# A change to a kernel

A Trainium2 kernel in raw Bass. Each change is traced through the code before it is run; then its result is given, and at the end why.

## The reference

~~~python
import numpy as np
import jax
import jax.numpy as jnp
def _softmax(x, axis=-1):
    return jax.nn.softmax(x, axis=axis)
def _gelu(x):
    return jax.nn.gelu(x, approximate=True)
def _silu(x):
    return jax.nn.silu(x)
def _sigmoid(x):
    return jax.nn.sigmoid(x)
def _layernorm(x, axis=-1, eps=1e-5):
    m = jnp.mean(x, axis=axis, keepdims=True)
    v = jnp.var(x, axis=axis, keepdims=True)
    return (x - m) / jnp.sqrt(v + eps)
def _scatter_add(tgt, idx, src, axis=0):
    return tgt.at[idx].add(src)
def _segment_sum(src, seg, n):
    return jax.ops.segment_sum(src, seg, n)
kernel_name = 'mk_adj_resnorm_d4_adj_128_d11013'
def setup_inputs(seed: int = 0):
    np.random.seed(seed)
    _w = jnp.asarray
    def _rec_inputs():
        import jax
        import jax.numpy as jnp
        _gk = jax.random.key(seed)
        x = -0.000929 + 1 * jax.random.normal(jax.random.fold_in(_gk, 1), (8192, 128), jnp.float32)
        _a = jax.random.bernoulli(jax.random.fold_in(_gk, 2), 0.00195312, (8192, 8192))
        _a = jnp.logical_or(_a, jnp.swapaxes(_a, -1, -2))
        _a = jnp.logical_or(_a, jnp.eye(8192, dtype=bool))
        adj = _a.astype(jnp.int32)
        return x, adj
    x, adj = _rec_inputs()
    def _L0_gnn_setup():
        import jax
        import jax.numpy as jnp
        import numpy as np
        from jax import lax
        N = 8192
        F = 128
        CHUNK = 64
        key = jax.random.key(seed)
        kx, ka = jax.random.split(key)
        X = jax.random.normal(kx, (N, F), dtype=jnp.float32)
        adj = jax.random.randint(ka, (N, N), 0, 2, dtype=jnp.int32)
        return {'X': X, 'adj': adj}
    _L0_gnn_all = _L0_gnn_setup()
    _L0_gnn_in = {k: v for k, v in _L0_gnn_all.items() if k in ()}
    del _L0_gnn_all
    def _L1_gnn_setup():
        import jax, jax.numpy as jnp
        import numpy as np
        N = 8192
        IN = 128
        OUT = 128
        THR = 0.0001
        ALPHA = 0.2
        NEG = -1000000000.0
        key = jax.random.key(seed)
        k1, k2, k3, k4 = jax.random.split(key, 4)
        inp = jax.random.normal(k1, (N, IN), jnp.float32)
        W = jax.random.normal(k2, (IN, OUT), jnp.float32) * (1.414 * np.sqrt(2.0 / (IN + OUT)))
        a = jax.random.normal(k3, (2 * OUT, 1), jnp.float32) * (1.414 * np.sqrt(2.0 / (2 * OUT + 1)))
        adj = jax.random.randint(k4, (N, N), 0, 2, jnp.int32)
        return {'input': inp, 'W': W, 'a': a, 'adj': adj, 'M': N}
    _L1_gnn_all = _L1_gnn_setup()
    _L1_gnn_in = {k: v for k, v in _L1_gnn_all.items() if k in ('W', 'a', )}
    del _L1_gnn_all
    def _L2_gnn_setup():
        import jax, jax.numpy as jnp
        import numpy as np
        N = 8192
        IN_F = 128
        OUT_F = 128
        ALPHA = 0.2
        NEG_FILL = -9000000000000000.0
        key = jax.random.key(seed)
        k_adj, k_h, k_w, k_a = jax.random.split(key, 4)
        adj = jax.random.randint(k_adj, (N, N), 0, 2, dtype=jnp.int32)
        h = jax.random.normal(k_h, (N, IN_F), dtype=jnp.float32)
        W = jax.random.normal(k_w, (IN_F, OUT_F), dtype=jnp.float32) * (2.0 / (IN_F + OUT_F)) ** 0.5
        a = jax.random.normal(k_a, (2 * OUT_F, 1), dtype=jnp.float32) * (2.0 / (2 * OUT_F + 1)) ** 0.5
        return {'adj': adj, 'h': h, 'W': W, 'a': a}
    _L2_gnn_all = _L2_gnn_setup()
    _L2_gnn_in = {k: v for k, v in _L2_gnn_all.items() if k in ('W', 'a', )}
    del _L2_gnn_all
    def _L3_gnn_setup():
        import jax, jax.numpy as jnp
        import numpy as np
        NEG_INF = -1000000000.0
        key = jax.random.key(seed)
        k1, k2, k3, k4 = jax.random.split(key, 4)
        N, Fin, Fout = (8192, 128, 128)
        h = jax.random.normal(k1, (N, Fin), dtype=jnp.float32)
        adj = jax.random.randint(k2, (N, N), 0, 2, dtype=jnp.int32)
        W = jax.random.normal(k3, (Fin, Fout), dtype=jnp.float32) * (1.0 / np.sqrt(Fin))
        a = jax.random.normal(k4, (2 * Fout,), dtype=jnp.float32) * (1.0 / np.sqrt(2 * Fout))
        return {'h': h, 'adj': adj, 'W': W, 'a': a}
    _L3_gnn_all = _L3_gnn_setup()
    _L3_gnn_in = {k: v for k, v in _L3_gnn_all.items() if k in ('W', 'a', )}
    del _L3_gnn_all
    return {
        "x": x,
        "adj": adj,
        "L1_gnn_W": _L1_gnn_in["W"],
        "L1_gnn_a": _L1_gnn_in["a"],
        "L2_gnn_W": _L2_gnn_in["W"],
        "L2_gnn_a": _L2_gnn_in["a"],
        "L3_gnn_W": _L3_gnn_in["W"],
        "L3_gnn_a": _L3_gnn_in["a"],
    }
def reference(x, adj, L1_gnn_W, L1_gnn_a, L2_gnn_W, L2_gnn_a, L3_gnn_W, L3_gnn_a):
    import jax
    import jax.numpy as jnp
    def _L0_gnn_ref(X, adj):
        import jax
        import jax.numpy as jnp
        import numpy as np
        from jax import lax
        N = 8192
        F = 128
        CHUNK = 64
        neg = jnp.finfo(X.dtype).min
        mask = adj != 0
        n, f = X.shape
        def body(_, mrows):
            vals = jnp.max(jnp.where(mrows[:, :, None], X[None, :, :], neg), axis=1)
            has_nbr = jnp.any(mrows, axis=1)
            return (None, jnp.where(has_nbr[:, None], vals, jnp.zeros((), X.dtype)))
        _, out = lax.scan(body, None, mask.reshape(n // CHUNK, CHUNK, n))
        return out.reshape(n, f)
    def _L1_gnn_ref(input, W, a, adj, M):
        import jax, jax.numpy as jnp
        import numpy as np
        N = 8192
        IN = 128
        OUT = 128
        THR = 0.0001
        ALPHA = 0.2
        NEG = -1000000000.0
        h = input @ W
        a_src = a[:OUT, 0]
        a_dst = a[OUT:, 0]
        e = jax.nn.leaky_relu((h[:M] @ a_src)[:, None] + (h @ a_dst)[None, :], negative_slope=ALPHA)
        valid = (adj[:M] > 0) & (h.sum(axis=1) != 0)[None, :]
        att = jax.nn.softmax(jnp.where(valid, e, NEG), axis=1)
        att = jnp.where(valid, att, 0.0)
        L = valid.sum(axis=1).astype(h.dtype)
        top = att.max(axis=1)
        attention = jnp.where(att >= THR, att, 0.0) * L[:, None]
        attention = jnp.where((top > THR)[:, None], attention, 0.0)
        h_prime = attention @ h
        return jax.nn.elu(h[:M] + h_prime)
    def _L2_gnn_ref(adj, h, W, a):
        import jax, jax.numpy as jnp
        import numpy as np
        N = 8192
        IN_F = 128
        OUT_F = 128
        ALPHA = 0.2
        NEG_FILL = -9000000000000000.0
        Wh = h @ W
        Wh1 = Wh @ a[:OUT_F, :]
        Wh2 = Wh @ a[OUT_F:, :]
        e = jax.nn.leaky_relu(Wh1 + Wh2.T, ALPHA)
        attention = jnp.where(adj > 0, e, jnp.float32(NEG_FILL))
        attention = jax.nn.softmax(attention, axis=1)
        h_prime = attention @ Wh
        return jax.nn.elu(h_prime)
    def _L3_gnn_ref(h, adj, W, a):
        import jax, jax.numpy as jnp
        import numpy as np
        NEG_INF = -1000000000.0
        Fout = W.shape[1]
        Wh = h @ W
        a1, a2 = (a[:Fout], a[Fout:])
        s_key = Wh @ a1
        s_qry = Wh @ a2
        e = jax.nn.leaky_relu(s_qry[:, None] + s_key[None, :], negative_slope=0.2)
        scores = jnp.where(adj > 0, e, jnp.float32(NEG_INF))
        attention = jax.nn.softmax(scores, axis=1)
        h_prime = attention @ Wh
        return jax.nn.elu(h_prime)
    x = _layernorm(x + _L0_gnn_ref(x, adj), axis=-1)
    x = _layernorm(x + _L1_gnn_ref(x, L1_gnn_W, L1_gnn_a, adj, 8192), axis=-1)
    x = _layernorm(x + _L2_gnn_ref(adj, x, L2_gnn_W, L2_gnn_a), axis=-1)
    x = _layernorm(x + _L3_gnn_ref(x, adj, L3_gnn_W, L3_gnn_a), axis=-1)
    return x
_drawn_inputs = setup_inputs
def setup_inputs(seed=0):
    import zlib
    import numpy as np
    out = dict(_drawn_inputs(seed))
    spreads = {}
    factors = {}
    for name, (base, spread) in spreads.items():
        noise = np.random.default_rng([zlib.crc32(name.encode()), seed]).standard_normal(out[name].shape)
        drawn = base * np.exp(spread * noise) if base else spread * noise
        out[name] = jnp.asarray(drawn.astype(out[name].dtype))
    for name, factor in factors.items():
        out[name] = (out[name] * factor).astype(out[name].dtype)
    return out
~~~

## The kernel

This version passes the check below. Parts that the changes do not touch are left out, as marked.

~~~python
from contextlib import ExitStack
import concourse.bass as bass
from concourse import mybir
F32 = mybir.dt.float32
BF16 = mybir.dt.bfloat16
FP8 = mybir.dt.float8e4
I32 = mybir.dt.int32
U32 = mybir.dt.uint32
U8 = mybir.dt.uint8
U16 = mybir.dt.uint16
ALU = mybir.AluOpType
ACT = mybir.ActivationFunctionType
AXX = mybir.AxisListType.X
P = 128
N = 8192
F = 128
T = N // P
WORD = 16
WPG = P // WORD
# ... lines 20 to 25 stand in the diff
SIZES = (12, 3, 2, 2, 5)
GROUPS = len(SIZES)
FIRST = [sum(SIZES[:g]) for g in range(GROUPS)]
SURE = 2
HALF = SLOTS // 2
LATER = 2
SRT = (SLOTS + 7) // 8 * 8
CI = 512
NC = N // CI
# ... lines 35 to 63 left out
def hold(eng, sem, value):
    eng.wait_ge(sem, value)
    if not isinstance(value, int):
        eng.sem_inc(SPARE[0], 1)
# ... lines 68 to 82 left out
class Steps:
    def __init__(self, eng, sem, base=0):
        self.eng, self.sem, self.base, self.n = eng, sem, base, 0
    def did(self, ins):
        self.n += 1
        ins.then_inc(self.sem, 1)
    def settle(self):
        if self.base + self.n > 0:
            self.eng.wait_ge(self.sem, self.base + self.n)
    def do(self, ins):
        self.did(ins)
        self.settle()
class Tally:
    def __init__(self, eng, sem, start=0):
        self.eng, self.sem, self.n = eng, sem, 0
# ... lines 98 to 102 left out
    def did(self, ins):
        self.n += 1
        ins.then_inc(self.sem, 1)
    def settle(self):
        n, self.n = self.n, 0
        self.wait(n)
    def do(self, ins):
# ... lines 110 to 116 stand in the diff
        adjb = sb("adjb", [P, PIECES, PW], I32)
        stage = sb("stage", [P, 2, T, CI], FP8)
        lone = sb("lone", [P, 2, 2, CI], FP8)
        top = sb("top", [P, 2, CI], F32)
        merged = sb("merged", [P, CI], F32)
# ... lines 122 to 136 stand in the diff
        missed = sb("missed", [P, 1], F32)
        missed_all = sb("missed_all", [P, 1], F32)
        flag = sb("flag", [P, 1], I32)
        ones = sb("ones", [P, 1], BF16)
        tp = [ctx.enter_context(nc.psum_tensor(f"tp{i}", [P, TRB, P], BF16)) for i in range(2)]
        tally = ctx.enter_context(nc.psum_tensor("tally", [P, T, COLS], F32))
        first_ps = ctx.enter_context(nc.psum_tensor("first_ps", [P, 2, CI], F32))
        sums = ctx.enter_context(nc.psum_tensor("sums", [P, 2, CI], F32))
        cnt, code_ps, before = tally[:, :, COLS - 1], tally[:, :, 0:WPG], tally[:, :, WPG:COLS - 1]
        turned_ps = tp[1][:, :, :].rearrange("p a b -> p (a b)").bitcast(F32)
        need_ps = tp[1][0:1, 0, 0:8].bitcast(F32)
        high = keys[:, 0:NW]
        low_half = adjb[:, :, :].bitcast(BF16).rearrange("p h (n two) -> p h n two", two=2)[:, :, :, 0]
        x_in = sem("x_in")
        x_copied = sem("x_copied")
        split = sem("split")
        low_ready = sem("low_ready")
        low_in = sem("low_in")
        adj_in = [sem(f"adj_in{h}") for h in range(PIECES)]
        transposed = sem("transposed")
# ... lines 157 to 162 stand in the diff
        need_made = sem("need_made")
        need_summed = sem("need_summed")
        need_in = sem("need_in")
        sums_ready = sem("sums_ready")
# ... lines 167 to 173 left out
        idx_ready = sem("idx_ready")
# ... lines 175 to 195 left out
        def _(sp):
            sp.dma_start(nm[:, :, :], x.rearrange("(t p) f -> p t f", p=P)).then_inc(x_in, 16)
            for h in range(PIECES):
                sp.dma_start(adjb[:, h, :], adj[0:P, h * PW:(h + 1) * PW]).then_inc(adj_in[h], 16)
            with sp.Fori(1, T) as t:
                for h in range(PIECES):
                    hold(sp, transposed, (t - 1) * 8 + (h + 1) * HT)
                    sp.dma_start(adjb[:, h, :], adj[bass.ds(t * P, P), h * PW:(h + 1) * PW]).then_inc(adj_in[h], 16)
            sp.wait_ge(flag_ready, 1)
            more = sp.value_load(flag[0:1, 0:1], min_val=0, max_val=1)
            with sp.If(more != 0):
                with sp.Fori(0, T) as t:
                    hold(sp, fb_adj_used, t + 1)
                    sp.dma_start(fb_rows, adj[bass.ds(t * P, P), :]).then_inc(fb_adj, 16)
                    with sp.Fori(0, N // FJ) as s:
                        hold(sp, fb_step, (t * (N // FJ) + s) * 3 + 1)
                        sp.dma_start(
                            xb, x[bass.ds(s * FJ, FJ), :].rearrange("j f -> (j f)").partition_broadcast(P),
# ... lines 214 to 222 stand in the diff
            extra = Tally(pool, low_in, 16)
            pool.sem_inc(blanked, 1)
            for free in (upper_free, lower_free, rest_free):
                pool.sem_inc(free, 1)
            def gather(k, first, number, done):
                for s in range(first, first + number):
                    pool.indirect_dma_start(ring[:, s, :], None, x_ext,
                                            bass.IndirectOffsetOnAxis(ap=idx[:, k, s:s + 1], axis=0)).then_inc(done, 16)
# ... lines 231 to 234 left out
            def tile(t, k, paced=True):
# ... lines 236 to 252 left out
                for g in range(SURE, GROUPS):
                    rows = pool.value_load(need_i[0:1, k, g - SURE:g - SURE + 1], min_val=0, max_val=P)
                    with pool.If(rows != 0):
                        gather(k, FIRST[g], SIZES[g], low_in)
                        pool.reg_add(extra.reg, extra.reg, 16 * SIZES[g])
                    with pool.If(rows == 0):
                        nc.gpsimd.memset(ring[:, FIRST[g]:FIRST[g] + SIZES[g], :], -BIG).then_inc(blanked, 1)
# ... lines 260 to 265 left out
            report()
            pool.wait_ge(missed_ready, 1)
            nc.gpsimd.partition_all_reduce(missed_all[:, :], missed[:, :], P, bass.bass_isa.ReduceOp.max).then_inc(missed_shared, 1)
# ... lines 269 to 278 stand in the diff
                            if quad > 0:
                                act.wait_ge(stage_out[q], quad * STORES * 16)
                        hold(act, transposed, t * 8 + e + 1)
# ... lines 282 to 309 left out
        def _(pe):
# ... lines 311 to 319 left out
            def rows_in_need(s, k, turns):
                hold(pe, evacuated, (s + 2) * 8 + 2 if turns else T * 8 + 2)
                hold(pe, need_made, s + 1)
                nc.tensor.matmul(need_ps, ones[:, :], need[:, k % 2, :], start=True, stop=True).then_inc(need_summed, 1)
# ... lines 324 to 344 left out
            def phase(t, q, k, turns=True, needs=True, quad=None, tops=True):
                for e in range(8):
# ... lines 347 to 375 left out
                    if turns and e >= 2:
# ... lines 377 to 381 left out
                        if e == 7:
                            last.then_inc(counted, 1)
# ... lines 384 to 395 left out
        def _(dve):
            dve.sem_inc(sums_used, 1)
            dve.sem_inc(cnt_used, 1)
            steps = Steps(dve, dve_step)
            side = Steps(dve, side_step)
# ... lines 401 to 406 stand in the diff
                nc.vector.tensor_copy(xs[:, k, :, :], nm[:, :, :]).then_inc(split, 1)
                dve.wait_ge(split, 2 * k + 1)
                if k < 2:
                    nc.vector.tensor_tensor(out=nm[:, :, :], in0=nm[:, :, :], in1=xs[:, k, :, :], op=ALU.subtract).then_inc(split, 1)
                    dve.wait_ge(split, 2 * k + 2)
            dve.wait_ge(low_in, 16)
            def pair(p, n):
                hold(dve, sums_ready, p + 1)
                if n == 0:
                    nc.vector.tensor_copy(top[:, :, :], sums[:, :, :]).then_inc(sums_used, 1)
                else:
                    nc.vector.tensor_tensor(out=top[:, :, :], in0=top[:, :, :], in1=sums[:, :, :], op=ALU.max).then_inc(sums_used, 1)
# ... lines 419 to 426 left out
            def merge(quad):
                hold(dve, sums_used, (quad + 1) * (T // 2) + 1)
                nc.vector.tensor_tensor(out=merged[:, :], in0=top[:, 0, :], in1=top[:, 1, :], op=ALU.max).then_inc(top_merged, 1)
# ... lines 430 to 433 left out
            def phase(t, k, extracts=True, finishes=True, quad=None, tops=True):
# ... lines 435 to 438 left out
                def bits(ap):
                    return ap.bitcast(I32)
# ... lines 441 to 444 left out
                by_group = lambda ap: ap.rearrange("p (g w) -> p g w", w=WPG)
                if tops:
                    merge(quad - 1)
                if finishes:
                    hold(dve, gathered, (old + 1) * 16 * SIZES[0])
# ... lines 450 to 457 stand in the diff
                step(0)
                if tops:
                    take_top(quad - 1)
# ... lines 461 to 475 stand in the diff
                    side.settle()
                    nc.vector.tensor_tensor(out=by_group(x), in0=code_ps, in1=by_group(high), op=ALU.subtract).then_inc(cnt_used, 1)
                if finishes:
                    into(old, 0, 2).then_inc(lower_free, 1)
                if extracts:
                    hold(dve, cnt_used, s + 2)
                    steps.do(nc.vector.tensor_scalar(bits(high), bits(x), EXPONENT, None, ALU.bitwise_and))
                    steps.did(nc.vector.tensor_tensor(out=x, in0=x, in1=high, op=ALU.subtract))
                step(2)
                if extracts:
                    steps.settle()
                    steps.did(nc.vector.tensor_tensor(out=bits(x), in0=bits(x), in1=code_no[:, :], op=ALU.bitwise_or))
                    side.did(nc.vector.tensor_tensor(out=bits(high), in0=bits(high), in1=code_no[:, :], op=ALU.bitwise_or))
# ... lines 489 to 521 left out
                if extracts:
                    side.settle()
                    steps.settle()
                    steps.did(nc.vector.max(out=srt[:, 0:8], in_=keys[:, :]))
                step(5)
                for r in range(1, SRT // 8):
                    if extracts:
                        steps.settle()
                        steps.did(nc.vector.match_replace(out=keys[:, :], in_to_replace=srt[:, 8 * r - 8:8 * r], in_values=keys[:, :], imm_value=0.0))
                        steps.settle()
                        steps.did(nc.vector.max(out=srt[:, 8 * r:8 * r + 8], in_=keys[:, :]))
# ... lines 533 to 549 stand in the diff
                phase(TC + k, k, quad=0, tops=False)
            for quad in range(2, NC):
                for k in range(TC):
                    phase(quad * TC + k, k, quad=quad - 1)
            for k in range(TC):
                phase(T + k, k, extracts=k < 1, finishes=k < 3, quad=NC - 1)
            dve.wait_ge(lower_free, T + 1)
            dve.wait_ge(rest_free, T + 1)
            merge(NC - 1)
# ... lines 559 to 569 stand in the diff
            dve.wait_ge(flag_ready, 1)
            for q in range(2):
                dve.wait_ge(stage_out[q], NC // 2 * STORES * 16)
            more = dve.value_load(flag[0:1, 0:1], min_val=0, max_val=1)
            with dve.If(more != 0):
                dve.sem_inc(fb_adj_used, 1)
                dve.sem_inc(fb_step, 1)
                chunks = N // FJ
                with dve.Fori(0, T) as t:
                    hold(dve, fb_adj, (t + 1) * 16)
                    nc.vector.tensor_scalar(lim, fb_rows, 0.0, 2.0, ALU.not_equal, ALU.mult).then_inc(nm_done, 1)
                    hold(dve, nm_done, t * 3 + 1)
                    nc.vector.tensor_scalar(lim, lim, -1.0, BIG, ALU.add, ALU.mult).then_inc(nm_done, 1)
                    nc.vector.memset(ring[:, 0, :], -BIG).then_inc(nm_done, 1)
                    hold(dve, nm_done, t * 3 + 3)
                    with dve.Fori(0, chunks) as s:
                        n = (t * chunks + s) * 3 + 1
                        hold(dve, fb_x, (t * chunks + s + 1) * 16)
                        nc.vector.tensor_tensor(
                            out=tmp.rearrange("p (j f) -> p j f", f=F), in0=xb.rearrange("p (j f) -> p j f", f=F),
                            in1=lim[:, bass.ds(s * FJ, FJ)].unsqueeze(2).to_broadcast([P, FJ, F]), op=ALU.min).then_inc(fb_step, 1)
                        hold(dve, fb_step, n + 1)
                        nc.vector.tensor_reduce(ring[:, 1, :], tmp.rearrange("p (j f) -> p f j", f=F), axis=AXX, op=ALU.max).then_inc(fb_step, 1)
# ... lines 593 to 595 left out
                    nc.vector.tensor_copy(nm[:, bass.ds(t, 1), :].rearrange("p o f -> p (o f)"), ring[:, 0, :]).then_inc(fb_adj_used, 1)
                    hold(dve, fb_adj_used, t + 2)
def first_norm(nc, x, X, deg, has, stats):
    with ExitStack() as ctx:
        sem = SEMS[0]
# ... lines 601 to 608 left out
        def _(dve):
# ... lines 610 to 614 left out
            for t in range(T):
                nc.vector.bn_stats(bn[:, t, :], X[:, t, :]).then_inc(bn_done, 1)
            dve.wait_ge(bn_done, T)
            for t in range(T):
                nc.vector.bn_aggr(stats[:, t, :], bn[:, t, :]).then_inc(ag_done, 1)
            dve.wait_ge(ag_done, T)
def attention_layer(nc, layer, W, a_src, a_dst, mask_t, X, has, stats, rstd, ident, lastrow, nhd, dest, out=None):
    cut, fresh = layer == 1, layer <= 2
    with ExitStack() as ctx:
        sb = lambda n, s, d: ctx.enter_context(nc.sbuf_tensor(f"{n}_{layer}", s, d))
        names = [0]
        def sem(n):
            names[0] += 1
            return SEMS[0](f"{n}_{layer}")
# ... lines 629 to 665 left out
        with ExitStack() as pctx:
# ... lines 667 to 688 left out
            def _(pool):
                pool.wait_ge(dm_sb, 1)
                nc.gpsimd.partition_all_reduce(D[:, 0:1 + cut], dm[:, 0:1 + cut], P, bass.bass_isa.ReduceOp.max).then_inc(d_all, 1)
            @block.tensor
            def _(pe):
                def weights():
                    pe.wait_ge(w_in, 48)
                    nc.tensor.transpose(banks[4][:, 0:P], Wn[:, :], ident[:, :]).then_inc(wt_ps, 1)
# ... lines 697 to 726 left out
            def _(act):
                nc.scalar.preload_act_table_set(LN_EXP)
                if fresh:
                    act.wait_ge(eps_made, 1)
                    nc.scalar.activation(rstd[:, :], stats[:, :, 1], ACT.Ln, bias=epsc[:, 0:1]).then_inc(rstd_made, 1)
                    act.wait_ge(rstd_made, 1)
                    nc.scalar.activation(rstd[:, :], rstd[:, :], ACT.Exp, scale=-0.5).then_inc(rstd_made, 1)
# ... lines 734 to 737 left out
                nc.scalar.activation(E[:, :], sdh[:, :, 1], ACT.Exp, bias=nb[:, 0:1], scale=0.8).then_inc(egb, 1)
                nc.scalar.activation(G[:, :], sdh[:, :, 1], ACT.Exp, bias=nb[:, 1:2], scale=0.2).then_inc(egb, 1)
                if cut:
                    nc.scalar.activation(B[:, :], sdh[:, :, 1], ACT.Exp, bias=nb[:, 2:3]).then_inc(egb, 1)
                    nc.scalar.activation(qcol[:, :], zcol[:, :], ACT.Exp, scale=-0.8).then_inc(egb, 1)
            @block.vector
            def _(dve):
# ... lines 745 to 750 left out
                if fresh:
                    dve.wait_ge(rstd_made, 2)
                    for g in range(T // NORM):
# ... lines 754 to 756 left out
                        nc.vector.tensor_tensor(out=X[:, at, :], in0=X[:, at, :], in1=wide(rstd[:, at]), op=ALU.mult).then_inc(x_ready, 1)
# ... lines 758 to 779 left out
                nc.vector.tensor_reduce(dm[:, 0:1], sdh[:, :, 1], axis=AXX, op=ALU.max).then_inc(dm_sb, 1)
# ... lines 781 to 888 left out
        def _(sp):
            def store(c):
                hold(sp, x_normed, (c + 1) * TC)
                col = bass.ds(c * TC, TC)
                sp.dma_start(out.rearrange("(t p) f -> p t f", p=P)[:, col, :], X[:, col, :]).then_inc(out_written, 16)
# ... lines 894 to 904 left out
        if cut:
            @block.gpsimd
            def _(pool):
                chain_steps = Tally(pool, chain)
                def next_parts(c):
                    nc.gpsimd.tensor_copy(now[:, :, :], colparts[:, bass.ds(c * TC, TC), :]).then_inc(now_made, 1)
                def next_rowq(c):
                    nc.gpsimd.tensor_copy(rowq[:, :, :], qz[:, bass.ds(c * TC, TC), :]).then_inc(rowq_made, 1)
                next_rowq(0)
                next_parts(0)
                def chunk(c, b):
# ... lines 916 to 925 left out
                    nc.gpsimd.tensor_copy(xt[:, :], XT[:, bass.ds(c * CI, CI)]).then_inc(xt_made, 1)
# ... lines 927 to 929 left out
        else:
            @block.gpsimd
            def _(pool):
                def load(c, b):
                    pool.dma_start(nhc[0:1, b, :], nhd[:, bass.ds(c * CI, CI)]).then_inc(nh_in[b], 16)
# ... lines 935 to 941 left out
        def _(pe):
            def row_terms(c):
                if cut and (not isinstance(c, int) or c > 0):
                    hold(pe, th_done, c)
                nc.tensor.matmul(row_bank[:, :], Urep[:, :], XT[:, bass.ds(c * CI, CI)], start=True, stop=True).then_inc(z_ps, 1)
# ... lines 947 to 1049 left out
        def _(act):
# ... lines 1051 to 1057 left out
            def spread(c):
                hold(act, mv_made, (c + 1) * TC)
                nc.scalar.activation(rs[:, :], mv[:, :, 1], ACT.Ln, bias=epsc[:, 0:1]).then_inc(rs_made, 1)
                hold(act, rs_made, c * 2 + 1)
                nc.scalar.activation(rs[:, :], rs[:, :], ACT.Exp, scale=-0.5).then_inc(rs_made, 1)
            def chunk(c, b, first):
                hold(act, q_used, c + 1)
                hold(act, z_ps, c + 1)
                nc.scalar.activation(z[:, b, :], banks[7][:, :], ACT.Relu, bias=D[:, 0:1]).then_inc(z_made, 1)
                hold(act, z_made, c + 1)
                nc.scalar.activation(qb[:, b, :], z[:, b, :], ACT.Exp, scale=-0.8).then_inc(q_ready, 1)
# ... lines 1069 to 1072 left out
            def row_values(c, b):
# ... lines 1074 to 1077 left out
                nc.scalar.activation(qb[:, b, :], row_bank[:, :], ACT.Relu, bias=D[:, 0:1]).then_inc(z_made, 1)
                hold(act, z_made, c + 1)
                nc.scalar.activation(qb[:, b, :], qb[:, b, :], ACT.Exp, scale=-0.8).then_inc(q_ready, 1)
# ... lines 1081 to 1083 left out
            def limits(c, b, expo_of=None):
                nc.scalar.preload_act_table_set(STEPS_SET)
                for j in range(T):
# ... lines 1087 to 1092 left out
                    nc.scalar.activation(above[:, j % AR, :], lift_ps[j % 2][:, :], ACT.Sigmoid, bias=offset[:, j:j + 1], saturate=False).then_inc(g_made, 1)
# ... lines 1094 to 1101 left out
                nc.scalar.activation(bsum[:, :], den3[:, :, 0], ACT.Copy, scale=THR, bias=TINY).then_inc(bsum_made, 1)
                hold(act, bsum_made, c + 1)
                for k in range(TC):
                    nc.scalar.activation(logs[:, k:k + 1], den3[:, k, 1:2], ACT.Ln, bias=bsum[:, k:k + 1], scale=rowq[:, k, 0:1]).then_inc(ln_done, 1)
                hold(act, ln_done, (c + 1) * TC)
                for k in range(TC):
                    nc.scalar.activation(over[:, k:k + 1], logs[:, k:k + 1], ACT.Relu, bias=rowq[:, k, 1:2], scale=-4.0).then_inc(over_made, 1)
                nc.scalar.activation(part8[:, :], logs[:, :], ACT.Copy, scale=0.8).then_inc(over_made, 1)
                hold(act, over_made, (c + 1) * (TC + 1))
                for k in range(TC):
                    nc.scalar.activation(limit[:, k:k + 1], over[:, k:k + 1], ACT.Exp, bias=part8[:, k:k + 1], scale=-0.8).then_inc(limit_made, 1)
# ... lines 1113 to 1145 left out
        def _(dve):
# ... lines 1147 to 1158 left out
            def ratio_step(c, b, k):
# ... lines 1160 to 1164 left out
                else:
                    nc.vector.tensor_tensor(out=ratio[:, b, :], in0=den3[:, :, 2], in1=safe[:, :], op=ALU.mult).then_inc(ratio_made, 1)
# ... lines 1167 to 1207 left out
            def standardise(c):
                hold(dve, rs_made, c * 2 + 2)
                hold(dve, mv_made, (c + 1) * TC)
                for k in range(TC):
                    xk = X[:, bass.ds(c * TC + k, 1), :].rearrange("p o f -> p (o f)")
                    nc.vector.tensor_scalar(xk, xk, mv[:, k, 0:1], rs[:, k:k + 1], ALU.subtract, ALU.mult).then_inc(x_normed, 1)
            def weigh(i):
                at = slice(i * GXP, (i + 1) * GXP)
                wide = F if cut else F - 1
                nc.vector.tensor_tensor(out=GX[:, at, 0:wide], in0=X[:, at, 0:wide], in1=G[:, at].unsqueeze(2).to_broadcast([P, GXP, wide]), op=ALU.mult).then_inc(gx_made, 1)
                if not cut:
                    nc.vector.tensor_copy(GX[:, at, F - 1], G[:, at]).then_inc(gx_made, 1)
            def chunk(c, b, first, last_chunk=False):
# ... lines 1221 to 1225 left out
                if cut:
                    hold(dve, th_done, c + 1)
                    def keep(j):
                        if j % QJ == 0:
                            hold(dve, mask_in[b][j // QJ], wait_of(c, b))
                        nc.vector.scalar_tensor_tensor(out=u[:, j % 4, :], in0=theta[:, b, :], scalar=E[:, j:j + 1], in1=m[:, b, j, :],
                                                       op0=ALU.is_le, op1=ALU.mult, saturate=False).then_inc(u_made, 1)
                    keep(0)
                    for j in range(T):
# ... lines 1235 to 1240 left out
                        nc.vector.scalar_tensor_tensor(out=w[:, j % WR, :], in0=q, scalar=E[:, j:j + 1], in1=u[:, j % 4, :],
                                                       op0=ALU.max, op1=ALU.mult).then_inc(w_made, 1)
# ... lines 1243 to 1246 left out
                else:
                    for j in range(T):
# ... lines 1249 to 1253 left out
                        nc.vector.scalar_tensor_tensor(out=w[:, j % WR, :], in0=q, scalar=E[:, j:j + 1], in1=m[:, b, j, :],
                                                       op0=ALU.max, op1=ALU.mult).then_inc(w_made, 1)
# ... lines 1256 to 1271 left out
def program(nc, x, adj, W1, a1, W2, a2, W3, a3, out):
    mask_t = nc.dram_tensor("mask_t", [NC, P, T * CI], U8, kind="Internal").ap()
    x_ext = nc.dram_tensor("x_ext", [N + P, F], F32, kind="Internal").ap()
    nhd = nc.dram_tensor("nhd", [1, N], F32, kind="Internal").ap()
    with ExitStack() as ctx:
        SPARE[:] = [ctx.enter_context(nc.semaphore("spare"))]
        sb = lambda n, s, d: ctx.enter_context(nc.sbuf_tensor(n, s, d))
        X = sb("X", [P, T, F], F32)
        ident = sb("ident", [P, P], F32)
        lastrow = sb("lastrow", [P, P], F32)
        deg = sb("deg", [P, T], F32)
        has = sb("has", [P, T], F32)
        stats = sb("stats", [P, T, 2], F32)
        rstd = sb("rstd", [P, T], F32)
        sel = sb("sel", [P, 3, 1], F32)
        with Phase(nc), ExitStack() as c0:
            sb0 = lambda n, s, d: c0.enter_context(nc.sbuf_tensor(n, s, d))
            ident_b = sb0("ident_b", [P, P], BF16)
# ... lines 1290 to 1301 stand in the diff
                def _(pool):
                    s = Steps(pool, made)
                    s.do(nc.gpsimd.memset(ident[:, :], 0.0))
# ... lines 1305 to 1311 stand in the diff
                    s.do(nc.gpsimd.affine_select(out=power_f, in_=power_f, compare_op=ALU.is_ge, fill=0.0, base=WORD - 1, pattern=[[WORD, WPG]], channel_multiplier=-1))
                    s.do(nc.gpsimd.iota(code_no[:, :], pattern=[[1, NW]], base=0, channel_multiplier=0))
                    s.do(nc.gpsimd.memset(earlier[:, :], 1.0))
                    s.do(nc.gpsimd.affine_select(out=earlier[:, :], in_=earlier[:, :], compare_op=ALU.is_ge, fill=0.0, base=WORD - 1, pattern=[[WORD, WPG - 1]], channel_multiplier=-1))
                    s.do(nc.gpsimd.memset(firsts_f[:, :, :], -1.0))
                    for op, fill, base, pattern, sign in (
                            (ALU.is_ge, 0.0, -1, [[-WORD, WPG], [-1, WORD]], 1),
                            (ALU.is_ge, 0.0, WORD - 1, [[WORD, WPG], [0, WORD]], -1),
# ... lines 1320 to 1326 stand in the diff
                        for at in range(0, P, 32):
                            for r in rows:
                                s.do(nc.gpsimd.affine_select(out=sel[:, k, :], in_=sel[:, k, :], compare_op=ALU.not_equal, fill=1.0, base=-(at + r), pattern=[[0, 1]], channel_multiplier=1))
                @block.vector
                def _(dve):
                    dve.wait_ge(made, 5)
                    nc.vector.tensor_copy(ident_b[:, :], ident[:, :]).then_inc(used, 1)
                    nc.vector.tensor_scalar(power_i[:, :], power_i[:, :], 23, None, ALU.logical_shift_left).then_inc(used, 1)
                    dve.wait_ge(made, 7)
                    nc.vector.tensor_copy(powers[:, 0:WPG], power_i[:, :].bitcast(F32)).then_inc(again, 1)
                    nc.vector.memset(powers[:, COLS - 1:COLS], 1.0).then_inc(again, 1)
                    dve.wait_ge(made, 10)
                    nc.vector.tensor_copy(powers[:, WPG:COLS - 1], earlier[:, :]).then_inc(again, 1)
# ... lines 1340 to 1350 stand in the diff
            nhT = c2.enter_context(nc.sbuf_tensor("nhT", [T, P], F32))
            tps = c2.enter_context(nc.psum_tensor("tps", [T, P], F32))
            a, b, c, d = (SEMS[0](n) for n in ("nh_a", "nh_b", "nh_c", "nh_d"))
            block = c2.enter_context(nc.Block())
            @block.vector
            def _(dve):
                nc.vector.tensor_scalar(nohas[:, :], has[:, :], -1.0, 1.0, ALU.mult, ALU.add).then_inc(a, 1)
# ... lines 1358 to 1360 left out
            def _(pe):
                pe.wait_ge(a, 1)
                nc.tensor.transpose(tps[:, :], nohas[:, :], ident[:, :]).then_inc(b, 1)
# ... lines 1364 to 1395 left out
~~~

## The check

Each version is built for the chip and then run in the instruction-level simulator with its race detector on. The run must end, and the outputs must be finite and agree with the reference within bounds. A version can fail by a data race, a semaphore race, a deadlock, NaN or inf, wrong values, a read of memory that it has not written, or a refusal by the build. The simulator fills memory that was never written with NaN and refuses most reads of bytes that still belong to an earlier tile.

## Change 1, to the kernel above

~~~diff
--- before.py
+++ after.py
@@ -20,6 +20,7 @@
 COLS = 2 * WPG
 NW = N // WORD
 EXPONENT = 0x7F800000
+TOP_BIT = 2.0 ** WORD
 MORE = 8
 DEEP = 4
 SLOTS = 24
@@ -110,7 +111,7 @@
         self.did(ins)
         self.settle()
 def neighbour_max(nc, x, adj, mask_t, x_ext, nm, deg, consts):
-    ident_b, ident, powers, code_no, firsts, blank, found, due = consts
+    ident_b, ident, powers, code_no, firsts, row_no, found, due, stats = consts
     with ExitStack() as ctx:
         sb = lambda n, s, d: ctx.enter_context(nc.sbuf_tensor(n, s, d))
         sem = SEMS[0]
@@ -122,15 +123,17 @@
         ring = sb("ring", [P, SLOTS, F], F32)
         xs = sb("xs", [P, 3, T, F], BF16)
         codes = sb("codes", [P, NW], F32)
+        opens = sb("opens", [P, T, WPG], F32)
+        top_bit = sb("top_bit", [P, 1], F32)
         keys = sb("keys", [P, NW + (DEEP - 1) * MORE], F32)
         many = sb("many", [P, MORE], F32)
         many_no = sb("many_no", [P, MORE], I32)
         many_high = sb("many_high", [P, DEEP - 1, MORE], F32)
         srt = sb("srt", [P, SRT], F32)
-        bit = sb("bit", [P, SRT], I32)
+        bit = stats[:, 0:SRT, 1].bitcast(I32)
         base = sb("base", [P, SRT], I32)
         pad = sb("pad", [P, SRT], F32)
-        junk = sb("junk", [P, T], F32)
+        junk = stats[:, :, 0]
         idx = sb("idx", [P, 2, SRT], U32)
         need = sb("need", [P, 2, 4], BF16)
         need_i = sb("need_i", [1, 2, 4], I32)
@@ -157,6 +160,8 @@
         evacuated = sem("evacuated")
         stage_out = [sem("stage_out0"), sem("stage_out1")]
         counted = sem("counted")
+        opens_made = sem("opens_made")
+        opens_free = sem("opens_free")
         cnt_used = sem("cnt_used")
         first_made = sem("first_made")
         lone_made = sem("lone_made")
@@ -214,9 +219,9 @@
                         ).then_inc(fb_x, 16)
         @block.gpsimd
         def _(pool):
-            pool.dma_start(x_ext[0:N, :], x).then_inc(x_copied, 16)
+            pool.dma_start(x_ext[P:P + N, :], x).then_inc(x_copied, 16)
             pool.wait_ge(low_ready, 1)
-            pool.dma_start(x_ext[N:N + P, :], top[:, 0, 0:F]).then_inc(low_in, 16)
+            pool.dma_start(x_ext[0:P, :], top[:, 0, 0:F]).then_inc(low_in, 16)
             pool.wait_ge(x_copied, 16)
             pool.wait_ge(low_in, 16)
             blanks = Tally(pool, blanked, 1)
@@ -269,10 +274,14 @@
         @block.scalar
         def _(act):
             act.sem_inc(evacuated, 2)
+            act.wait_ge(opens_free, 1)
             def lone_pair(p, b):
                 hold(act, first_made, p + 1)
                 nc.scalar.activation(lone[:, b, :, :], first_ps[:, :, :], ACT.Relu, saturate=False).then_inc(lone_made, 1)
             def phase(t, q, k, turn=True, needs=True, pairs=None, quad=None):
+                if 1 <= t <= T:
+                    act.wait_ge(counted, t)
+                    nc.scalar.activation(opens[:, :, 1:WPG], before, ACT.Relu, bias=top_bit[:, 0:1], scale=-TOP_BIT).then_inc(opens_made, 1)
                 for e in range(8):
                     if turn:
                         if k == 0 and e == 0:
@@ -401,6 +410,8 @@
             tree = Steps(dve, ring_step)
             nc.vector.memset(top[:, 0, 0:F], -BIG).then_inc(low_ready, 1)
             steps.do(nc.vector.memset(ones[:, :], 1.0))
+            steps.do(nc.vector.memset(opens[:, :, :], TOP_BIT))
+            nc.vector.memset(top_bit[:, :], TOP_BIT).then_inc(opens_free, 1)
             steps.do(nc.vector.memset(need[:, :, :], 0.0))
             dve.wait_ge(x_in, 16)
             for k in range(3):
@@ -450,8 +461,9 @@
                     larger(0, 0, h // 2, h // 2).then_inc(upper_free, 1)
                 if extracts:
                     hold(dve, counted, s + 1)
-                    steps.did(nc.vector.tensor_scalar(bits(by_group(high)), bits(code_ps), EXPONENT, None, ALU.bitwise_and))
-                    side.did(nc.vector.tensor_scalar(junk[:, :], cnt, -1.0, 0.0, ALU.add, ALU.max))
+                    hold(dve, opens_made, s + 1)
+                    steps.did(nc.vector.tensor_tensor(out=bits(by_group(high)), in0=bits(code_ps), in1=bits(opens[:, :, :]), op=ALU.bitwise_and))
+                    side.did(nc.vector.tensor_scalar(junk, cnt, -1.0, 0.0, ALU.add, ALU.max))
                     side.did(nc.vector.tensor_reduce(deg[:, bass.ds(s, 1)], cnt, axis=AXX, op=ALU.add))
                 if tops:
                     hold(dve, top_merged, quad)
@@ -461,15 +473,11 @@
                 if finishes:
                     hold(dve, upper_free, old + 2)
                     tree.did(larger(0, 0, h // 4, h // 4))
-                if extracts:
-                    steps.settle()
-                    steps.did(nc.vector.scalar_tensor_tensor(out=by_group(high)[:, :, 1:WPG], in0=before, scalar=0.0, in1=by_group(high)[:, :, 1:WPG],
-                                                             op0=ALU.is_equal, op1=ALU.mult))
                 if finishes:
                     tree.did(larger(0, 0, 1, 1))
                 if extracts:
                     side.settle()
-                    side.did(nc.vector.tensor_reduce(due[:, bass.ds(s, 1)], junk[:, :], axis=AXX, op=ALU.add))
+                    side.did(nc.vector.tensor_reduce(due[:, bass.ds(s, 1)], junk, axis=AXX, op=ALU.add))
                 step(1)
                 if extracts:
                     steps.settle()
@@ -533,17 +541,16 @@
                     step(5 + r)
                 if extracts:
                     steps.settle()
-                    steps.did(nc.vector.tensor_scalar(pad[:, :], srt[:, :], 1.0, None, ALU.is_ge))
-                    steps.did(nc.vector.tensor_scalar(bit[:, :], bits(srt[:, :]), 23, None, ALU.logical_shift_right))
+                    steps.did(nc.vector.tensor_scalar(bit, bits(srt[:, :]), 23, None, ALU.logical_shift_right))
                     steps.did(nc.vector.tensor_scalar(base[:, :], bits(srt[:, :]), NW - 1, 4, ALU.bitwise_and, ALU.logical_shift_left))
+                    side.did(nc.vector.tensor_scalar(pad[:, :], srt[:, :], 1.0, TOP_BIT, ALU.is_ge, ALU.mult))
                     steps.settle()
-                    steps.did(nc.vector.tensor_tensor(out=base[:, :], in0=base[:, :], in1=bit[:, :], op=ALU.add))
-                    nc.vector.tensor_copy(need[:, (k + 1) % 2, 0:GROUPS - SURE], pad[:, FIRST[SURE]:FIRST[-1] + 1:SIZES[SURE]]).then_inc(need_made, 1)
+                    steps.did(nc.vector.tensor_tensor(out=base[:, :], in0=base[:, :], in1=bit, op=ALU.add))
+                    nc.vector.tensor_scalar(need[:, (k + 1) % 2, 0:GROUPS - SURE], srt[:, FIRST[SURE]:FIRST[-1] + 1:SIZES[SURE]], 1.0, None, ALU.is_ge).then_inc(need_made, 1)
+                    side.settle()
                     side.did(nc.vector.tensor_reduce(found[:, bass.ds(s, 1)], pad[:, 0:SLOTS], axis=AXX, op=ALU.add))
                     steps.settle()
-                    side.settle()
-                    steps.do(nc.vector.scalar_tensor_tensor(out=pad[:, :], in0=base[:, :], scalar=blank[:, 0:1], in1=pad[:, :], op0=ALU.add, op1=ALU.mult))
-                    nc.vector.tensor_scalar(idx[:, (k + 1) % 2, :], pad[:, :], blank[:, 1:2], None, ALU.add).then_inc(idx_ready, 1)
+                    nc.vector.scalar_tensor_tensor(out=idx[:, (k + 1) % 2, :], in0=pad[:, :], scalar=row_no[:, 0:1], in1=base[:, :], op0=ALU.max, op1=ALU.min).then_inc(idx_ready, 1)
             for t in range(1, TC):
                 phase(t, t, finishes=t >= 3)
             for k in range(TC):
@@ -559,11 +566,11 @@
             take_top(NC - 1)
             dve.wait_ge(top_used, NC)
             lowest = junk
-            steps.do(nc.vector.tensor_reduce(lowest[:, :], nm[:, :, :], axis=AXX, op=ALU.min))
-            steps.did(nc.vector.tensor_tensor(out=due[:, :], in0=due[:, :], in1=found[:, :], op=ALU.not_equal))
-            steps.do(nc.vector.scalar_tensor_tensor(out=lowest[:, :], in0=lowest[:, :], scalar=0.0, in1=deg[:, :], op0=ALU.is_le, op1=ALU.mult))
-            steps.do(nc.vector.tensor_scalar(lowest[:, :], lowest[:, :], 1.0, None, ALU.min))
-            steps.do(nc.vector.tensor_tensor(out=due[:, :], in0=due[:, :], in1=lowest[:, :], op=ALU.max))
+            steps.do(nc.vector.tensor_reduce(lowest, nm[:, :, :], axis=AXX, op=ALU.min))
+            steps.did(nc.vector.scalar_tensor_tensor(out=due[:, :], in0=due[:, :], scalar=TOP_BIT, in1=found[:, :], op0=ALU.mult, op1=ALU.not_equal))
+            steps.do(nc.vector.scalar_tensor_tensor(out=lowest, in0=lowest, scalar=0.0, in1=deg[:, :], op0=ALU.is_le, op1=ALU.mult))
+            steps.do(nc.vector.tensor_scalar(lowest, lowest, 1.0, None, ALU.min))
+            steps.do(nc.vector.tensor_tensor(out=due[:, :], in0=due[:, :], in1=lowest, op=ALU.max))
             nc.vector.tensor_reduce(missed[:, :], due[:, :], axis=AXX, op=ALU.max).then_inc(missed_ready, 1)
             dve.wait_ge(missed_shared, 1)
             nc.vector.tensor_copy(flag[:, :], missed_all[:, :]).then_inc(flag_ready, 1)
@@ -1290,12 +1297,12 @@
             powers = sb0("powers", [P, COLS], BF16)
             code_no = sb0("code_no", [P, NW], I32)
             firsts = sb0("firsts", [P, P], BF16)
-            blank = sb0("blank", [P, 2], F32)
+            row_no = sb0("row_no", [P, 1], F32)
             with ExitStack() as c1:
                 power_i = c1.enter_context(nc.sbuf_tensor("power_i", [P, WPG], I32))
                 earlier = c1.enter_context(nc.sbuf_tensor("earlier", [P, WPG - 1], F32))
                 firsts_f = c1.enter_context(nc.sbuf_tensor("firsts_f", [P, WPG, WORD], F32))
-                blank_i = c1.enter_context(nc.sbuf_tensor("blank_i", [P, 1], I32))
+                row_i = c1.enter_context(nc.sbuf_tensor("row_i", [P, 1], I32))
                 made, used, again = (SEMS[0](n) for n in ("made", "used", "again"))
                 block = c1.enter_context(nc.Block())
                 @block.gpsimd
@@ -1305,7 +1312,7 @@
                     s.do(nc.gpsimd.affine_select(out=ident[:, :], in_=ident[:, :], compare_op=ALU.not_equal, fill=1.0, base=0, pattern=[[-1, P]], channel_multiplier=1))
                     s.do(nc.gpsimd.memset(lastrow[:, :], 0.0))
                     s.do(nc.gpsimd.affine_select(out=lastrow[:, :], in_=lastrow[:, :], compare_op=ALU.not_equal, fill=1.0, base=-(P - 1), pattern=[[0, P]], channel_multiplier=1))
-                    s.do(nc.gpsimd.iota(power_i[:, :], pattern=[[-WORD, WPG]], base=127, channel_multiplier=1))
+                    s.do(nc.gpsimd.iota(power_i[:, :], pattern=[[-WORD, WPG]], base=P, channel_multiplier=1))
                     pool.wait_ge(used, 2)
                     power_f = power_i[:, :].bitcast(F32)
                     s.do(nc.gpsimd.affine_select(out=power_f, in_=power_f, compare_op=ALU.is_ge, fill=0.0, base=0, pattern=[[-WORD, WPG]], channel_multiplier=1))
@@ -1320,7 +1327,7 @@
                             (ALU.is_ge, -1.0, 0, [[-WORD, WPG], [0, WORD]], 1),
                             (ALU.not_equal, 1.0, 0, [[-WORD, WPG], [-1, WORD]], 1)):
                         s.do(nc.gpsimd.affine_select(out=firsts_f[:, :, :], in_=firsts_f[:, :, :], compare_op=op, fill=fill, base=base, pattern=pattern, channel_multiplier=sign))
-                    s.do(nc.gpsimd.iota(blank_i[:, :], pattern=[[0, 1]], base=N, channel_multiplier=1))
+                    s.do(nc.gpsimd.iota(row_i[:, :], pattern=[[0, 1]], base=0, channel_multiplier=1))
                     s.do(nc.gpsimd.memset(sel[:, :, :], 0.0))
                     for k in range(3):
                         rows = range(3 * k, (3, 6, 7)[k])
@@ -1340,11 +1347,9 @@
                     dve.wait_ge(made, 15)
                     nc.vector.tensor_copy(firsts[:, :], firsts_f[:, :, :].rearrange("p w b -> p (w b)")).then_inc(again, 1)
                     dve.wait_ge(made, 16)
-                    nc.vector.tensor_copy(blank[:, 1:2], blank_i[:, :]).then_inc(again, 1)
+                    nc.vector.tensor_copy(row_no[:, :], row_i[:, :]).then_inc(again, 1)
                     dve.wait_ge(again, 5)
-                    nc.vector.tensor_scalar(blank[:, 0:1], blank[:, 1:2], -1.0, -127.0, ALU.mult, ALU.add).then_inc(again, 1)
-                    dve.wait_ge(again, 6)
-            neighbour_max(nc, x, adj, mask_t, x_ext, X, deg, (ident_b, ident, powers, code_no, firsts, blank, has, rstd))
+            neighbour_max(nc, x, adj, mask_t, x_ext, X, deg, (ident_b, ident, powers, code_no, firsts, row_no, has, rstd, stats))
             first_norm(nc, x, X, deg, has, stats)
         with Phase(nc), ExitStack() as c2:
             nohas = c2.enter_context(nc.sbuf_tensor("nohas", [P, T], F32))
~~~

### Trace

1. Hunks, in order.
 - `TOP_BIT = 2.0 ** WORD` is new (65536).
 - `consts` now carries `row_no` and `stats`.
 - `opens` [P,64,8] F32 and `top_bit` are new; `bit` and `junk` become views of `stats`.
 - Semaphores `opens_made` and `opens_free` are new.
 - `x_ext` is laid out with blank rows 0..127 and x at 128.
 - ACT gains one Relu per phase with `1 <= t <= T`.
 - DVE gains two memsets; its AND takes `opens`; the `is_equal` instruction and one `steps.settle()` go.
 - The index tail is rewritten.
 - The final check compares `due * TOP_BIT` with `found`.
 - The constants hunk changes the `power_i` base from 127 to 128, replaces `blank` by `row_no`, and ends at `again` 5.

2. Powers. The iota gives p - 16w + 128, shifted left by 23. Inside a word (p - 16w = 0..15) the exponent is 128..143, so the powers are 2..65536, exact in BF16. A tally code is at most 131070, exact in fp32. Outside the word, at p=127, w=0, the value is 255<<23 = 0x7F800000, which is +inf. The old base reached 254 there, which is finite. The first `affine_select` tests p - 16w >= 0 and keeps it; the second tests 15 - 127 >= 0, false, and writes `fill=0.0`. Only then does `powers[:, 0:WPG]` read it (`made` 7). An inf therefore exists in one scratch element from the shift until the second select writes it. A select replaces without arithmetic, so no NaN follows. Whether the simulator objects to this scratch inf is not shown, and the Trainium skill does not say.

3. `opens`. `before` column i counts neighbours at p <= 15+16i, the words before word i+1. Relu(65536 - 65536*n) is 65536 for n=0 and 0 otherwise. The bits of 65536 are 0x47800000, exponent 10001111b. An AND with exponent 1000xxxx preserves the exponent and clears the mantissa; code 0 gives 0. Word 0 keeps 65536 from the memset. The result equals the removed two-step computation on the new scale.

4. Operands. The ACT Relu reads fp32 PSUM, with an SBUF [P,1] bias, and writes SBUF. The DVE AND has one PSUM and one SBUF input, both [P,64,8] int32 views. That obeys the one-PSUM-input rule of the Trainium skill's PSUM page.

5. Start of `opens`. `steps.do` waits for the memset of `opens`; the `top_bit` memset then increments `opens_free`. ACT's `act.wait_ge(opens_free, 1)` precedes every Relu. Both writes are ordered before ACT.

6. Handshake. ACT phase 1 waits `counted` 1, makes `opens_made` 1; DVE for s=0 waits `counted` 1 and `opens_made` 1. In a middle phase, t=30 pairs with s=29 and 30. At t=64=T, `1 <= t <= T` still runs for s=63. Could ACT overwrite `opens` while DVE reads it? The AND is settled before `code_ps - high`, which increments `cnt_used`. The next tally and `counted` come from PE; its wait on `cnt_used` is in left-out lines. With that wait the reuse is ordered.

7. PSUM banks. `tally` is 64*16*4 = 4096 bytes, two banks. ACT reads after `counted`; DVE touches it only after `opens_made`, and ACT next reads after the following `counted`. The two readers do not overlap.

8. Deadlock question: does PE need ACT's phase t before it can give `counted` t? The printed increment is under `if turns and e >= 2` at `e == 7`, so tile t-1 is counted within its own phase, which needs phase t-1 evacuations. `rows_in_need(s)` waits for evacuations through phase s+1 and for `need_made` s+1, made by DVE phase s+1 after ACT opened it. No printed cycle. ACT's calls around T are left out.

9. Removed settle. It waited on `dve_step`, covering the AND. `larger(0, 0, 1, 1)` reads what `larger(0, 0, h // 4, h // 4)` wrote, tracked by `tree` (`ring_step`), which that settle never covered. The body of `larger` is left out. The AND itself is still covered by `steps.settle()` after `step(1)`.

10. Index. A full slot: exponent 128+b plus 16*word gives 128 + row, the new place in `x_ext`. `pad` = 65536, so min(65536, base) = base, at most 8319 of 8320 rows. An empty slot: exponent 0, `base` = 16*code_no, `pad` = 0, result min(p, base) in 0..127, always a blank row. `need` now tests `srt` directly, already settled. `pad` is settled by `side.settle()` before both readers, `base` by `steps.settle()`.

11. `found`. The `side.settle()` now stands before the reduce rather than after it. For s=63 no later extracting phase settles it. The final comparison reads `found`. Before that, DVE waits on its later instructions, for example `steps.do(... lowest ...)` directly ahead. The Trainium skill's PSUM page calls VectorE's queue strict FIFO, and the Vector page says the pipe is flushed per op and one intervening op removes the stale read. Here whole phases and waits on later completions intervene. A small detector risk remains.

12. Final check. 65536*due is exact and equals 65536*count when all are found. `stats[:, :, 0]` and `[:, 0:24, 1]` are disjoint bytes, written before each read; `first_norm` writes `stats` afterwards.

13. Constants. `made` reaches 16 at `row_i`; `again` counts two for powers, one for earlier, one for firsts, one for `row_no`: 5.

14. Space. Global 35084, constants 2596: 37680. Adding 32768+65536+2048+4096+2048+12288+49152 = 167936 gives 205616. Then codes 2048, opens 2048, top_bit 4, keys 2144: 211860. Small ones: 32+32+96+96+96+96+192+16+32+14 = 702, so 212562. The limit is about 208 KiB, about 212,800. Rounding to 32 bytes adds about 206, giving 212768. It fits, narrowly, thanks to the `stats` views.

15. Weighing. Arithmetic, layout and handshake agree. The riskiest new access is ACT's rewrite of `opens`, closed by `act.wait_ge(counted, t)` behind `cnt_used`. Remaining doubts are the transient inf of step 2, then the narrow space, then `found`. The forecast is a pass.

Verdict before the run: it passes the check (chance of passing: 70 in 100).

### Result

The version produced NaN or inf.

~~~text
NonfiniteError: power_i has 1 nonfinite elements, 0.09765625%
~~~

## Trying a fix

Step 2 of the trace found this: with `base=P` the shift makes `power_i` at p=127, w=0 an infinity, and the selects access it as F32. That is the message's 1 nonfinite element, 1 of 128*8 = 1024, or 0.09765625%.

~~~diff
--- before.py
+++ after.py
@@ -1313,5 +1313,5 @@
                     s.do(nc.gpsimd.memset(lastrow[:, :], 0.0))
                     s.do(nc.gpsimd.affine_select(out=lastrow[:, :], in_=lastrow[:, :], compare_op=ALU.not_equal, fill=1.0, base=-(P - 1), pattern=[[0, P]], channel_multiplier=1))
-                    s.do(nc.gpsimd.iota(power_i[:, :], pattern=[[-WORD, WPG]], base=P, channel_multiplier=1))
+                    s.do(nc.gpsimd.iota(power_i[:, :], pattern=[[-WORD, WPG]], base=127, channel_multiplier=1))
                     pool.wait_ge(used, 2)
                     power_f = power_i[:, :].bitcast(F32)
@@ -1341,5 +1341,5 @@
                     nc.vector.tensor_scalar(power_i[:, :], power_i[:, :], 23, None, ALU.logical_shift_left).then_inc(used, 1)
                     dve.wait_ge(made, 7)
-                    nc.vector.tensor_copy(powers[:, 0:WPG], power_i[:, :].bitcast(F32)).then_inc(again, 1)
+                    nc.vector.tensor_scalar(powers[:, 0:WPG], power_i[:, :].bitcast(F32), 2.0, None, ALU.mult).then_inc(again, 1)
                     nc.vector.memset(powers[:, COLS - 1:COLS], 1.0).then_inc(again, 1)
                     dve.wait_ge(made, 10)
~~~

The largest exponent field before the selects is again 254, so every scratch element is finite. After them the powers 1 to 32768 are doubled to 2 to 65536, exact in BF16, as `opens` and the index need. The counts of `made` and `again` and the space stay the same. What remains is a second fault hidden so far: the `opens` handshake with its left-out waits, the tight SBUF total or the settling of `found`. A pass is more likely than not. Chance of passing: 77 in 100.

The patched version passed the check.

The pass confirms that with `base=127` and the doubling in `powers[:, 0:WPG]` no infinity arises in `power_i`, and the rest of the change passes with it; the patched version was not run on a chip. The patch cures the fault and adds no wait. It gives up only the iota's new base, while the scale of 2 to 65536 stays. The two hunks were tested only together.

## Why change 1 failed

The rule comes from the check, which lists "NaN or inf" without limiting it to outputs, and the run applied it to a scratch tensor: an intermediate counts. Before the change `base=127` protected these lines, since the largest value was 2^127, which is finite.

On a chip (not run), a select that purely replaces would leave 0 and correct powers. How Pool's select treats inf is not settled here, so harm is unsettled.

The trace in hindsight. Step 2 found the exact element and called it inf, then wrote "A select replaces without arithmetic, so no NaN follows". That answers only for NaN, although the check lists "NaN or inf" as a failure. It left open whether a scratch inf counts, and that question was then given too little weight. The old base showed that the passing kernel stayed one exponent below inf. Step 15 then ranked the certain inf as a mere doubt.

Step 6 is also loose: "t=30 pairs with s=29 and 30" is wrong. ACT waits `counted` 30 and raises `opens_made` to 30, which is enough for DVE's `hold(dve, opens_made, s + 1)` at s = 29 but not at s = 30.

Step 14's bytes add up to 212562, and rounding each tensor up to 32 bytes adds its 206; that the build rounds so is not printed here. Steps 3, 10 and 13 recount correctly, and the patched version, with the same `opens`, index and `again` counts, passed.

To carry over. When a change raises an exponent built by integer shift and then read as F32, compute the largest field over the whole tile, masked elements included. A field of 255 is inf (or NaN, if mantissa bits are set) at the first float read, even if a later select overwrites it.
